# A change to a kernel

A Trainium2 kernel in raw Bass. Each change is traced through the code before it is run; then its result is given, and at the end why.

## The inputs

The reference program's inputs, by name, type and shape:

~~~text
x: float32 [2, 1024, 256]
ctx_1024: float32 [2, 77, 256]
mask_BxS2_bk0: bool [2, 77]
g_xattn: float32 [1]
g_ffn: float32 [1]
L0_xattn_W: float32 [256, 256]
L0_xattn_b: float32 [256]
L0_ffn_w_router: float32 [256, 8]
L0_ffn_fc1_w: float32 [8, 256, 512]
L0_ffn_fc2_w: float32 [8, 256, 256]
L0_ffn_gate_w: float32 [256, 512]
L0_ffn_up_w: float32 [256, 512]
L0_ffn_down_w: float32 [512, 256]
~~~

## The kernel

This version passes the check below. Parts that the changes do not touch are left out, as marked.

~~~python
import concourse.bass as bass
from concourse import mybir
from contextlib import ExitStack
F32 = mybir.dt.float32
F32R = mybir.dt.float32r
BF16 = mybir.dt.bfloat16
I32 = mybir.dt.int32
U8 = mybir.dt.uint8
ALU = mybir.AluOpType
ACT = mybir.ActivationFunctionType
X = mybir.AxisListType.X
P = 128
B, S, D = 2, 1024, 256
J = 77
E, I = 8, 256
F = 512
TOK = B * S
NT = TOK // P
TB = S // P
NG = 8
GT = NT // NG
GN = GT * P
K = D // P
FC = F // P
NS = 4
SN = TOK // NS
ST = SN // P
UNITS = NS * FC
REGION = TOK + P
PAD_ROW = E * REGION
ROW = D + 4
N_TILES = (2 * TOK + E * (P - 1)) // P
NOWHERE = 1.0e6
BIG = 1.0e30
EPS = 1e-5
SCH = 6
WCH = 3 * E
CHUNKS = SCH + WCH
SLOTS = 4
LOADS = 8
SMALL = 2 + K + K * E
NH = 2
HT = NT // NH
IN_A = 9
ORDER = list(range(SCH + 8)) + list(range(SCH + 12, CHUNKS)) + list(range(SCH + 8, SCH + 12))
def build(nc, x, ctx_t, ctx_in, mask, small, W_t, chunks, out):
    rows = nc.dram_tensor("rows", [PAD_ROW + P, ROW], F32).ap()
    parts = nc.dram_tensor("parts", [2 * TOK, D], F32).ap()
    x_v = x.rearrange("b (p t) d -> b p t d", t=TB)
    out_v = out.rearrange("b (p t) d -> b p t d", t=TB)
    parts_v = parts.rearrange("(k b p t) d -> k b p t d", k=2, b=B, t=TB)
    with ExitStack() as ctx:
        here = [16640]
        def at_byte(name, shape, dt, byte):
            return nc.alloc_sbuf_tensor_at(name, shape, dt, offset=byte)
        def sb(name, shape, dt=F32):
            n = 1
            for d in shape[1:]:
                n *= d
            n *= 2 if dt is BF16 else 1 if dt is U8 else 4
            h = at_byte(name, shape, dt, here[0])
            here[0] += (n + 31) // 32 * 32
            return h
        def sem(name):
            return ctx.enter_context(nc.semaphore(name))
        ew_hi_at = here[0]
        ew_hi = sb("ew_hi", [P, WCH, 512], F32R)
        ew_lo_at = here[0]
        ew_lo = sb("ew_lo", [P, WCH, 512], F32R)
        sw_at = here[0]
        sw_hi = sb("sw_hi", [P, SCH, 512], F32R)
        sw_lo = sb("sw_lo", [P, SCH, 512], F32R)
        acc = sb("acc", [P, NT, D])
        hrows_at = here[0]
        hrows = sb("hrows", [P, NT, ROW])
        ht_hi_at = here[0]
        ht_hi = sb("ht_hi", [P, K, TOK], F32R)
        ht_lo_at = here[0]
        ht_lo = sb("ht_lo", [P, K, TOK], F32R)
        act = sb("act", [P, 2, 512])
        act_hi = sb("act_hi", [P, 2, 512], F32R)
        act_lo = sb("act_lo", [P, 2, 512], F32R)
        sw_raw = at_byte("sw_raw", [P, SCH, 512], F32, sw_at + SCH * 2048)
        ew_raw = at_byte("ew_raw", [P, WCH, 512], F32, ew_lo_at)
        a1 = ew_hi_at + 12 * 2048
        xn = [at_byte(f"xn{i}", [P, GT, D], F32, a1 + 2048 * i) for i in range(2)]
        xt = [at_byte(f"xt{i}", [P, K, GN], F32, a1 + 4096 + 2048 * i) for i in range(2)]
        xp = [at_byte(f"xp{i}", [P, K, GN], F32, a1 + 8192 + 2048 * i) for i in range(2)]
        wt = at_byte("wt", [P, K, D], F32, a1 + 12288)
        y_sb_ = at_byte("y_ctx", [J, B, D], F32, a1 + 14336)
        yT = at_byte("yT", [P, K, B * J], F32, a1 + 16384)
        yp = at_byte("yp", [P, K, B * J], F32, a1 + 17664)
        a2 = a1 + 18944
        s_in = [at_byte(f"s_in{i}", [P, GT, J], F32, a2 + 640 * i) for i in range(2)]
# ... lines 95 to 113 left out
        before = sb("before", [P, P], BF16)
# ... lines 115 to 151 left out
        cum = sb("cum", [P, 5, E])
        turns_f = sb("turns_f", [P, 2, SLOTS])
        turns_i = sb("turns_i", [P, 2, SLOTS], I32)
        turns_n = sb("turns_n", [P, 2, SLOTS], I32)
        t_exp = sb("t_exp", [P, N_TILES])
        t_w = sb("t_w", [P, N_TILES], I32)
        t_off = sb("t_off", [P, N_TILES], I32)
        t_offf = sb("t_offf", [P, N_TILES])
        dst_tmp = sb("dst_tmp", [P, N_TILES])
        dst = sb("dst", [P, N_TILES], I32)
        w_t = sb("w_t", [P, N_TILES])
        pad_rows = sb("pad_rows", [P, ROW])
        assert here[0] <= 229376, here[0]
        bank = [ctx.enter_context(nc.psum_tensor(f"bank{i}", [P, 512], F32)) for i in range(8)]
        GU = ((bank[0], bank[1]), (bank[2], bank[3]))
        BD = (bank[4], bank[7])
        BP = (bank[1], bank[7])
        M_H, M_Y, M_A, M_X = (bank[0], bank[1]), (bank[4], bank[7]), (bank[2], bank[3]), (bank[5], bank[6])
        names = """const_i const_c const_r const_m stats1 mean1 pre1 rstd1 xn_ready yp_ps yp_r tanh_g tg_half mask_b wr_h wr_l
            xt_ps xt xp_ps xp sc_ps sc_in sc_max sc_exp eT_ps eT mt_ps s_inv coef resid stats2 mean2 pre2 pow2 rstd2 h_ready
            hT_ps ht_h ht_l lg_ps lg_read rt picked rank_ps placed wts w_sign w_tanh fields slots scattered pads tb tiles_known
            chunk_h chunk_lp chunk_lv gate_ps up_ps sil prod act_h act_l dn_ps dn_added
            xT_ps xT_h xT_l h1_ps m_sil m_prod aT_ps aT_h aT_l y2_ps y_sb dst_t dst_f w_f
            low_added done outs""".split()
        s = {n: sem(n) for n in names}
        x_in = [sem(f"x_in{g}") for g in range(NG)]
        small_in, wt_in, yT_in, y_in, mask_in = (sem(n) for n in ("small_in", "wt_in", "yT_in", "y_in", "mask_in"))
        chunk_in = [sem(f"chunk_in{i}") for i in range(CHUNKS // 2)]
        tile_in = [sem(f"tile_in{i}") for i in range(LOADS)]
        part_out = [sem(f"part_out{i}") for i in range(SLOTS)]
        low_in = [sem(f"low_in{g}") for g in range(NS)]
        high_in = [sem(f"high_in{g}") for g in range(NS)]
        def after(eng, name, value):
            if not (isinstance(value, int) and value <= 0):
                eng.wait_ge(s[name], value)
        def bc_mid(ap, n):
            return ap.unsqueeze(1).broadcast_to([ap.shape[0], n, ap.shape[1]])
        def bc_last(ap, n):
            return ap.unsqueeze(2).broadcast_to([ap.shape[0], ap.shape[1], n])
        def at(t3, i):
            return t3[:, bass.ds(i, 1), :].rearrange("p a d -> p (a d)")
        def batch_of(g):
            return g // (NG // B)
        def chunk_bufs(i):
            c = ORDER[i]
            raw_, hi_, lo_ = (sw_raw, sw_hi, sw_lo) if c < SCH else (ew_raw, ew_hi, ew_lo)
            c = c if c < SCH else c - SCH
            return raw_[:, c, :], hi_[:, c, :], lo_[:, c, :]
        def by_pool(i):
            return i < IN_A
        def chunks_at(slot_):
            return 1 if 1 <= slot_ <= IN_A else 0
        def cut_lo(eng, i):
            after(eng, "chunk_h", i + 1)
            raw_, hi_, lo_ = chunk_bufs(i)
            eng.tensor_tensor(out=lo_, in0=raw_, in1=hi_.bitcast(F32), op=ALU.subtract)\
                .then_inc(s["chunk_lp" if by_pool(i) else "chunk_lv"], 1)
        block = ctx.enter_context(nc.Block())
        @block.sync
        def _(sp):
            def load_x(g):
                b, t = g // (NG // B), GT * (g % (NG // B))
                sp.dma_start(acc[:, GT * g:GT * g + GT, :], x_v[b, :, t:t + GT, :]).then_inc(x_in[g], 16)
            load_x(0)
            sp.dma_start(sm[:], small).then_inc(small_in, 16)
            sp.dma_start(mrow[:], mask).then_inc(mask_in, 16)
            load_x(1)
            sp.wait_ge(x_in[0], 16)
            for g in range(2, NG):
                load_x(g)
            for i in range(0, CHUNKS, 2):
                c = ORDER[i]
                to = sw_raw[:, c:c + 2, :] if c < SCH else ew_raw[:, c - SCH:c - SCH + 2, :]
                sp.dma_start(to, chunks[c:c + 2].rearrange("c p n -> p c n")).then_inc(chunk_in[i // 2], 16)
            after(sp, "const_r", 6)
            sp.dma_start(rows[PAD_ROW:PAD_ROW + P, :], pad_rows[:]).then_inc(s["pads"], 16)
            after(sp, "tb", 2)
            for e in range(E):
                c = sp.value_load(cnti[0:1, 0, e:e + 1], min_val=0, max_val=TOK)
                sp.dma_start(rows[bass.ds(c + e * REGION, P), :], pad_rows[:]).then_inc(s["pads"], 16)
            after(sp, "pads", 16 * (E + 1))
            after(sp, "scattered", 16 * 2 * NT)
            after(sp, "tiles_known", 3)
            for t in range(N_TILES):
                after(sp, "xT_ps", t - LOADS + 1)
                after(sp, "w_f", t - LOADS + 1)
                off = sp.value_load(t_off[0:1, t:t + 1], min_val=0, max_val=PAD_ROW)
                sp.dma_start(hrows[:, t % LOADS, :], rows[bass.ds(off, P), :]).then_inc(tile_in[t % LOADS], 16)
            after(sp, "dn_ps", UNITS)
            for part, landed, buf in ((0, low_in, low_buf), (1, high_in, high_buf)):
                least = (TOK if part == 0 else 2 * TOK) // P // SLOTS
                n = [sp.value_load(turns_n[0:1, part, p:p + 1], min_val=16 * least, max_val=16 * N_TILES)
                     for p in range(SLOTS)]
                for p in range(SLOTS):
                    sp.wait_ge(part_out[p], n[p])
                for g in range(NS):
                    b, t = g // (NS // B), ST * (g % (NS // B))
                    sp.dma_start(buf[:, ST * g:ST * g + ST, :], parts_v[part, b, :, t:t + ST, :])\
                        .then_inc(landed[g], 16)
# ... lines 251 to 254 left out
        def _(pool):
# ... lines 256 to 262 left out
            def rstd(which, sl, ve, mv, nm, rs):
                n = sl.stop - sl.start
                pool.tensor_scalar(ve[:, sl], mv[:, sl, 1], EPS, None, ALU.add).then_inc(s["pre" + which], 1)
                pool.tensor_scalar(nm[:, sl], mv[:, sl, 0], -1.0, None, ALU.mult).then_inc(s["pre" + which], 1)
                pre[which] += 2
                pool.wait_ge(s["pre" + which], pre[which])
                return pool.tensor_tensor(out=rs[:, sl], in0=ve[:, sl], in1=half[:, 0:n], op=ALU.pow)
            def rstd_first(g0, g1):
                pool.wait_ge(s["mean1"], g1)
                rstd("1", slice(GT * g0, GT * g1), ve1, mv1, nm1, rs1).then_inc(s["rstd1"], g1 - g0)
            def norm_first(g):
                after(pool, "rstd1", g + 1)
                after(pool, "xt_ps", g - 1)
                for j in range(GT):
                    i = GT * g + j
                    pool.tensor_scalar(xn[g % 2][:, j, :], acc[:, i, :], nm1[:, i:i + 1], rs1[:, i:i + 1],
                                       ALU.add, ALU.mult).then_inc(s["xn_ready"], 1)
            def rstd_second(g):
                pool.wait_ge(s["mean2"], g + 1)
                sl = slice(GT * g, GT * g + GT)
                rstd("2", sl, ve2, mv2, nm2, rs2).then_inc(s["pow2"], 1)
                pool.wait_ge(s["pow2"], g + 1)
                pool.tensor_tensor(out=nb2[:, sl], in0=nm2[:, sl], in1=rs2[:, sl], op=ALU.mult).then_inc(s["rstd2"], 1)
            rstd_first(0, 1)
            norm_first(0)
            rstd_first(1, 2)
            pool.memset(ones[:], 1.0).then_inc(s["const_c"], 1)
            norm_first(1)
            pool.wait_ge(s["const_c"], 1)
            pool.affine_select(out=before[:], in_=ones[:], compare_op=ALU.is_gt, fill=0.0, base=0,
                               pattern=[[1, P]], channel_multiplier=-1).then_inc(s["const_c"], 1)
            for t_, step_, n_, base_, by_row in ((e_m8, 1, E, -E, 0), (e_reg, REGION, E, 0, 0),
                                                 (tix, 1, N_TILES, 0, 0), (e9, 1, E + 1, 0, 0),
                                                 (down3, -1, SLOTS, SLOTS - 1, 0)):
                pool.iota(t_[:], pattern=[[step_, n_]], base=base_, channel_multiplier=by_row,
                          allow_small_or_imprecise_dtypes=True).then_inc(s["const_c"], 1)
            pool.iota(hrows[:, :, D].rearrange("p (b t) -> p b t", b=B), pattern=[[S, B], [1, TB]], base=0,
                      channel_multiplier=TB, allow_small_or_imprecise_dtypes=True).then_inc(s["const_r"], 1)
            pool.memset(pad_rows[:, 0:D], 0.0).then_inc(s["const_r"], 1)
            pool.memset(pad_rows[:, D:D + 1], NOWHERE).then_inc(s["const_r"], 1)
            pool.memset(pad_rows[:, D + 1:ROW], 0.0).then_inc(s["const_r"], 3)
            def weigh(h):
                sl = slice(HT * h, HT * h + HT)
                after(pool, "picked", h + 1)
                pool.tensor_tensor(out=low_first[:, sl], in0=idx[:, 0, sl], in1=idx[:, 1, sl], op=ALU.subtract)\
                    .then_inc(s["wts"], 1)
                pool.tensor_tensor(out=wsm[:, 1, sl], in0=mx[:, 0, sl], in1=mx[:, 1, sl], op=ALU.subtract)\
                    .then_inc(s["wts"], 1)
                pool.wait_ge(s["wts"], 6 * h + 2)
                pool.tensor_scalar(i_low[:, sl], low_first[:, sl], 0.0, float(E), ALU.min, ALU.add).then_inc(s["wts"], 1)
                pool.tensor_scalar(wsm[:, 0, sl], low_first[:, sl], 0.0, 2.0, ALU.is_lt, ALU.mult).then_inc(s["wts"], 1)
                pool.wait_ge(s["wts"], 6 * h + 4)
                pool.tensor_tensor(out=hrows[:, sl, D + 1], in0=i_low[:, sl], in1=idx[:, 1, sl], op=ALU.add)\
                    .then_inc(s["fields"], 1)
                pool.tensor_scalar(wsm[:, 0, sl], wsm[:, 0, sl], -1.0, None, ALU.add).then_inc(s["wts"], 1)
                pool.wait_ge(s["wts"], 6 * h + 5)
                pool.tensor_tensor(out=wsm[:, 2, sl], in0=wsm[:, 0, sl], in1=wsm[:, 1, sl], op=ALU.mult)\
                    .then_inc(s["wts"], 1)
            def weight_fields(h):
                sl = slice(HT * h, HT * h + HT)
                after(pool, "tg_half", 2)
                after(pool, "w_tanh", h + 1)
                pool.tensor_scalar(hrows[:, sl, D + 2], wsm[:, 3, sl], tgh[:, 0:1], tgh[:, 0:1], ALU.mult, ALU.add)\
                    .then_inc(s["fields"], 1)
                pool.tensor_scalar(hrows[:, sl, D + 3], wsm[:, 3, sl], tgh[:, 1:2], None, ALU.mult)\
                    .then_inc(s["fields"], 1)
            def scatter(h):
                after(pool, "h_ready", HT * (h + 1))
                after(pool, "fields", 3 * (h + 1))
                after(pool, "const_r", 6)
                after(pool, "slots", h + 1)
                for n in range(2 * HT):
                    k, i = n % 2, n // 2
                    pool.indirect_dma_start(
                        out=rows, out_offset=bass.IndirectOffsetOnAxis(ap=slot[:, h, k, i:i + 1], axis=0),
                        in_=hrows[:, HT * h + i, :], in_offset=None, bounds_check=PAD_ROW - 1, oob_is_err=False,
                    ).then_inc(s["scattered"], 16)
            done = 0
            for t in range(NG + 2):
                if t in (1, 2, 3):
                    rstd_first(2 * t, 2 * t + 2)
                if 2 <= t + 1 < NG:
                    norm_first(t + 1)
                if 0 <= t - 2 < NG:
                    rstd_second(t - 2)
                for i in range(done, done + chunks_at(t)):
                    cut_lo(pool, i)
                done += chunks_at(t)
            weigh(0)
            weight_fields(0)
            scatter(0)
            weigh(1)
            weight_fields(1)
            scatter(1)
            for t in range(N_TILES):
                after(pool, "dst_f", t + 1)
                after(pool, "y_sb", t + 1)
                pool.indirect_dma_start(
                    out=parts, out_offset=bass.IndirectOffsetOnAxis(ap=dst[:, t:t + 1], axis=0),
                    in_=y_out[:, t % SLOTS, :], in_offset=None, bounds_check=2 * TOK - 1, oob_is_err=False,
                ).then_inc(part_out[t % SLOTS], 16)
        @block.scalar
        def _(a):
            a.dma_start(wt[:], W_t).then_inc(wt_in, 16)
            a.dma_start(yT[:], ctx_t).then_inc(yT_in, 16)
            a.dma_start(y_sb_[:], ctx_in).then_inc(y_in, 16)
            def hi(out_, in_, name):
                return a.activation(out_, in_, ACT.Identity).then_inc(s[name], 1)
            def cut_hi(i):
                a.wait_ge(chunk_in[i // 2], 16)
                if i == IN_A:
                    after(a, "mt_ps", NG)
                if i == CHUNKS - 4:
                    after(a, "tiles_known", 3)
                hi(chunk_bufs(i)[1], chunk_bufs(i)[0], "chunk_h")
            a.wait_ge(small_in, 16)
            a.activation(tg[:], sm[:, 0:2], ACT.Tanh).then_inc(s["tanh_g"], 1)
            hi(wr[:, :, 0:E], wr_raw, "wr_h")
            def context_relu():
                after(a, "yp_ps", 1)
                for o in range(K):
                    a.activation(yp[:, o, :], bank[7][:, o * B * J:(o + 1) * B * J], ACT.Relu, bias=bcol[:, o:o + 1])\
                        .then_inc(s["yp_r"], 1)
            def copy_xt(g):
                after(a, "xt_ps", g + 1)
                after(a, "xp_ps", K * (g - 1))
                hi(xt[g % 2][:], bank[0][:], "xt")
            def project_relu(g):
                after(a, "sc_ps", g - 1)
                for o in range(K):
                    after(a, "xp_ps", K * g + o + 1)
                    a.activation(xp[g % 2][:, o, :], BP[o][:, 0:GN], ACT.Relu, bias=bcol[:, o:o + 1])\
                        .then_inc(s["xp"], 1)
            def softmax_exp(g):
                after(a, "sc_max", g + 1)
                for j in range(GT):
                    i = GT * g + j
                    a.activation(s_in[g % 2][:, j, :], s_in[g % 2][:, j, :], ACT.Exp, bias=s_max[:, i:i + 1],
                                 accum_out=s_sum[:, i:i + 1]).then_inc(s["sc_exp"], 1)
            def copy_eT(g):
                after(a, "eT_ps", g + 1)
                after(a, "mt_ps", g - 1)
                hi(eT[g % 2][:], bank[3][0:J, 0:GN], "eT")
            def norm_second(g):
                after(a, "rstd2", g + 1)
                for j in range(GT):
                    i = GT * g + j
                    a.activation(hrows[:, i, 0:D], acc[:, i, :], ACT.Identity, bias=nb2[:, i:i + 1],
                                 scale=rs2[:, i:i + 1]).then_inc(s["h_ready"], 1)
            def turn_h(g):
                after(a, "hT_ps", g + 1)
                hi(ht_hi[:, :, g * GN:(g + 1) * GN], bank[5][:].rearrange("p (k n) -> p k n", k=K), "ht_h")
            def silu(n):
                after(a, "gate_ps", n + 1)
                after(a, "act_l", n - 1)
                a.activation(act[:, n % 2, :], GU[n % 2][0][:], ACT.Silu).then_inc(s["sil"], 1)
            def silu_hi(n):
                after(a, "prod", n + 1)
                after(a, "dn_ps", n - 1)
                hi(act_hi[:, n % 2, :], act[:, n % 2, :], "act_h")
            def weight_tanh(h):
                sl = slice(HT * h, HT * h + HT)
                after(a, "wts", 6 * (h + 1))
                a.activation(wsm[:, 3, sl], wsm[:, 2, sl], ACT.Tanh, scale=0.5).then_inc(s["w_tanh"], 1)
# ... lines 427 to 447 left out
            copy_eT(NG - 1)
            cut_hi(IN_A - 2)
            norm_second(NG - 2)
            turn_h(NG - 2)
            silu(1)
            silu_hi(0)
            cut_hi(IN_A - 1)
            norm_second(NG - 1)
            weight_tanh(0)
# ... lines 457 to 459 left out
            silu_hi(2)
            i = IN_A
            for n in range(3, UNITS - 1):
                silu(n)
                for i in range(i, min(i + 2, CHUNKS)):
                    cut_hi(i)
                i = min(i + 1, CHUNKS)
                silu_hi(n)
                if n == 6:
                    weight_tanh(1)
            def m_x(t, p):
                after(a, "xT_ps", t + 1)
                after(a, "h1_ps", t - 1)
                hi(m_xt_hi[:, p, :], M_X[p][:, 0:D], "xT_h")
            def m_silu(t, p):
                after(a, "h1_ps", t + 1)
                after(a, "aT_ps", t - 1)
                a.activation(act[:, p, 0:I], M_H[p][:, 0:I], ACT.Silu).then_inc(s["m_sil"], 1)
            def m_a(t, p):
                after(a, "aT_ps", t + 1)
                after(a, "y2_ps", t - 1)
                hi(act_hi[:, p, 0:I], M_A[p][:, 0:I], "aT_h")
            def m_y(t, p):
                after(a, "y2_ps", t + 1)
                after(a, "w_f", t + 1)
                if t >= SLOTS:
                    a.wait_ge(part_out[t % SLOTS], 16 * (t // SLOTS))
                a.activation(y_out[:, t % SLOTS, :], M_Y[p][:, 0:D], ACT.Identity, scale=w_t[:, t:t + 1])\
                    .then_inc(s["y_sb"], 1)
# ... lines 489 to 514 left out
        def _(v):
            TT, TS, STT = v.tensor_tensor, v.tensor_scalar, v.scalar_tensor_tensor
            def lo(out_, in_, hi_, name):
                return TT(out_, in_, hi_.bitcast(F32), ALU.subtract).then_inc(s[name], 1)
            def stats_first(g):
                v.wait_ge(x_in[g], 16)
                for j in range(GT):
                    v.bn_stats(st1[:, GT * g + j, :], acc[:, GT * g + j, :]).then_inc(s["stats1"], 1)
                v.wait_ge(s["stats1"], GT * g + GT)
                for j in range(GT):
                    ins = v.bn_aggr(mv1[:, GT * g + j, :], st1[:, GT * g + j, :])
                ins.then_inc(s["mean1"], 1)
            def softmax_in(g):
                after(v, "sc_ps", g + 1)
                after(v, "eT_ps", g - 1)
                TT(s_in[g % 2][:], bank[2][:, 0:GT * J].rearrange("p (t j) -> p t j", t=GT),
                   bc_mid(mbias[:, batch_of(g), :], GT), ALU.add).then_inc(s["sc_in"], 1)
                after(v, "sc_in", g + 1)
                v.tensor_reduce(s_max[:, GT * g:GT * g + GT], s_in[g % 2][:], X, ALU.max, negate=True)\
                    .then_inc(s["sc_max"], 1)
            def softmax_out(g):
                sl = slice(GT * g, GT * g + GT)
                after(v, "sc_exp", GT * (g + 1))
                v.reciprocal(s_inv[:, sl], s_sum[:, sl]).then_inc(s["s_inv"], 1)
                after(v, "s_inv", g + 1)
                TS(s_coef[:, sl], s_inv[:, sl], tg[:, 0:1], None, ALU.mult).then_inc(s["coef"], 1)
            def residual(g):
                after(v, "mt_ps", g + 1)
                after(v, "coef", g + 1)
                for j in range(GT):
                    i = GT * g + j
                    STT(out=acc[:, i, :], in0=bank[4][:, j * D:j * D + D], scalar=s_coef[:, i:i + 1], in1=acc[:, i, :],
                        op0=ALU.mult, op1=ALU.add).then_inc(s["resid"], 1)
            def stats_second(g):
                for j in range(GT):
                    after(v, "resid", GT * g + j + 1)
                    v.bn_stats(st2[:, GT * g + j, :], acc[:, GT * g + j, :]).then_inc(s["stats2"], 1)
                after(v, "stats2", GT * g + GT)
                for j in range(GT):
                    ins = v.bn_aggr(mv2[:, GT * g + j, :], st2[:, GT * g + j, :])
                ins.then_inc(s["mean2"], 1)
            def turn_h(g):
                after(v, "ht_h", g + 1)
                sl = slice(g * GN, (g + 1) * GN)
                lo(ht_lo[:, :, sl], bank[5][:].rearrange("p (k n) -> p k n", k=K), ht_hi[:, :, sl], "ht_l")
            def product(n):
                after(v, "sil", n + 1)
                after(v, "up_ps", n + 1)
                TT(act[:, n % 2, :], act[:, n % 2, :], GU[n % 2][1][:], ALU.mult).then_inc(s["prod"], 1)
            def product_lo(n):
                after(v, "act_h", n + 1)
                after(v, "dn_ps", n - 1)
                lo(act_lo[:, n % 2, :], act[:, n % 2, :], act_hi[:, n % 2, :], "act_l")
            def add_down(g):
                after(v, "dn_ps", FC * g + FC)
                for j in range(ST):
                    i = ST * g + j
                    STT(out=acc[:, i, :], in0=BD[j // 2][:, (j % 2) * D:(j % 2) * D + D], scalar=tg[:, 1:2],
                        in1=acc[:, i, :], op0=ALU.mult, op1=ALU.add).then_inc(s["dn_added"], 1)
            stats_first(0)
            stats_first(1)
            v.wait_ge(mask_in, 16)
            TS(mbias[:], mrow[:], -BIG, None, ALU.mult).then_inc(s["mask_b"], 1)
            after(v, "wr_h", 1)
            lo(wr[:, :, E:2 * E], wr_raw, wr[:, :, 0:E], "wr_l")
            after(v, "tanh_g", 1)
            TS(tgh[:, 0:1], tg[:, 1:2], 0.5, None, ALU.mult).then_inc(s["tg_half"], 1)
            TS(tgh[:, 1:2], tg[:, 1:2], -1.0 / TOK, None, ALU.mult).then_inc(s["tg_half"], 1)
            n = {"rt": 0, "tb": 0}
            def then(ins, name="rt"):
                ins.then_inc(s[name], 1)
                n[name] += 1
                v.wait_ge(s[name], n[name])
            def read_logits(h):
                after(v, "lg_ps", (NG // NH) * (h + 1))
                lp = bank[6][:, HT * h * 2 * E:HT * (h + 1) * 2 * E].rearrange("p (t e) -> p t e", e=2 * E)
                v.tensor_copy(lgx[:], lp).then_inc(s["lg_read"], 1)
            def top(h, k):
                sl = slice(HT * h, HT * h + HT)
                then(v.tensor_reduce(mx[:, k, sl], lg[:], X, ALU.max))
                then(TT(qa[:], lg[:], bc_last(mx[:, k, sl], E), ALU.is_equal))
                then(TT(qa[:], qa[:], bc_mid(e_m8[:], HT), ALU.mult))
                then(v.tensor_reduce(idx[:, k, sl], qa[:], X, ALU.min))
                then(TT(oh[:, k], bc_mid(e_m8[:], HT), bc_last(idx[:, k, sl], E), ALU.is_equal))
            def first_choice(h):
                after(v, "lg_read", h + 1)
                then(TT(lg[:], lgx[:, :, 0:E], lgx[:, :, E:2 * E], ALU.add))
                top(h, 0)
            def second_choice(h):
                sl = slice(HT * h, HT * h + HT)
                then(STT(out=lg[:], in0=oh[:, 0], scalar=-BIG, in1=lg[:], op0=ALU.mult, op1=ALU.add))
                top(h, 1)
                TT(pick[:, sl, :], oh[:, 0], oh[:, 1], ALU.add).then_inc(s["picked"], 1)
            def slots(h, ps):
                after(v, "rank_ps", h + 1)
                rk = ps[:, 0:HT * E].rearrange("p (t e) -> p t e", e=E)
                TT(place[:], rk, bc_mid(e_reg[:], HT), ALU.add).then_inc(s["placed"], 1)
                after(v, "placed", h + 1)
                then(TT(q[:].rearrange("p k t e -> p k (t e)"), oh[:].rearrange("p k t e -> p k (t e)"),
                        bc_mid(place[:].rearrange("p t e -> p (t e)"), 2), ALU.mult))
                then(v.tensor_reduce(slotf[:], q[:], X, ALU.add))
                v.tensor_copy(slot[:, h], slotf[:]).then_inc(s["slots"], 1)
            for t in range(NG):
                if 0 <= t - 2:
                    residual(t - 2)
                    stats_second(t - 2)
                if 0 <= t - 1:
                    if t == 1:
                        after(v, "mask_b", 1)
                    softmax_in(t - 1)
                if t in (0, 1, 2):
                    stats_first(2 * t + 2)
                    stats_first(2 * t + 3)
                if 0 <= t - 1:
                    softmax_out(t - 1)
                if 0 <= t - 3:
                    turn_h(t - 3)
            after(v, "const_c", 7)
            read_logits(0)
            residual(NG - 2)
            stats_second(NG - 2)
            softmax_in(NG - 1)
            turn_h(NG - 3)
            first_choice(0)
            second_choice(0)
            softmax_out(NG - 1)
            residual(NG - 1)
            stats_second(NG - 1)
            turn_h(NG - 2)
            product(0)
            product_lo(0)
            slots(0, bank[7])
            product(1)
            product_lo(1)
            turn_h(NG - 1)
            product(2)
            product_lo(2)
            read_logits(1)
            first_choice(1)
            product(3)
            second_choice(1)
            product_lo(3)
            product(4)
            product_lo(4)
            add_down(0)
            slots(1, bank[5])
            v.tensor_copy(cnt[:], bank[5][:, HT * E:(HT + 1) * E]).then_inc(s["tb"], 1)
            product(5)
            product_lo(5)
            cut_lo(v, IN_A + 0)
            n["tb"] = 1
            v.wait_ge(s["tb"], 1)
            then(v.tensor_copy(cnti[:, 0, :], cnt[:]), "tb")
            then(TS(cnti[:, 1, :], cnt[:], float(P - 1), None, ALU.add), "tb")
            then(TS(cnti[:, 2, :], cnti[:, 1, :], 7, None, ALU.arith_shift_right), "tb")
            then(v.tensor_copy(cum[:, 0, :], cnti[:, 2, :]), "tb")
            product(6)
            for i, d in enumerate((1, 2, 4)):
                v.tensor_copy(cum[:, i + 1, 0:d], cum[:, i, 0:d]).then_inc(s["tb"], 1)
                n["tb"] += 1
                then(TT(cum[:, i + 1, d:E], cum[:, i, d:E], cum[:, i, 0:E - d], ALU.add), "tb")
            for k in range(2):
                TS(turns_f[:, k, :], down3[:], cum[:, 3, E - 2 + k:E - 1 + k], None, ALU.add).then_inc(s["tb"], 1)
            n["tb"] += 2
            product_lo(6)
            cut_lo(v, IN_A + 1)
            cut_lo(v, IN_A + 2)
            v.wait_ge(s["tb"], n["tb"])
            then(v.tensor_copy(turns_i[:], turns_f[:]), "tb")
            TS(turns_n[:], turns_i[:], 2, 4, ALU.arith_shift_right, ALU.logical_shift_left).then_inc(s["tiles_known"], 1)
            then(TT(cmp9[:, :, 0:E], bc_mid(cum[:, 3, :], N_TILES), bc_last(tix[:], E), ALU.is_le), "tb")
            then(v.tensor_reduce(t_exp[:], cmp9[:, :, 0:E], X, ALU.add), "tb")
            TS(t_w[:], t_exp[:], float(E - 1), None, ALU.min).then_inc(s["tiles_known"], 1)
            then(TT(cum[:, 4, :], cum[:, 3, :], cum[:, 0, :], ALU.subtract), "tb")
            product(7)
            then(STT(out=cum[:, 2, :], in0=cum[:, 4, :], scalar=-float(P), in1=e_reg[:], op0=ALU.mult, op1=ALU.add), "tb")
            v.memset(cmp9b[:, :, E], float(PAD_ROW)).then_inc(s["tb"], 1)
            n["tb"] += 1
            then(STT(out=cmp9b[:, :, 0:E], in0=bc_last(tix[:], E), scalar=float(P), in1=bc_mid(cum[:, 2, :], N_TILES),
                     op0=ALU.mult, op1=ALU.add), "tb")
            product_lo(7)
            cut_lo(v, IN_A + 3)
            then(TT(cmp9[:], bc_mid(e9[:], N_TILES), bc_last(t_exp[:], E + 1), ALU.is_equal), "tb")
            then(TT(cmp9b[:], cmp9b[:], cmp9[:], ALU.mult), "tb")
            then(v.tensor_reduce(t_offf[:], cmp9b[:], X, ALU.add), "tb")
            v.tensor_copy(t_off[:], t_offf[:]).then_inc(s["tiles_known"], 1)
            i = IN_A + 4
            for u in range(8, UNITS - 1):
                product(u)
                product_lo(u)
                if u % FC == 1:
                    add_down(u // FC - 1)
                for i in range(i, min(i + (1 if u % FC == 1 else 3), CHUNKS)):
                    cut_lo(v, i)
                i = min(i + 1, CHUNKS)
            def m_x(t, p):
                after(v, "xT_h", t + 1)
                lo(m_xt_lo[:, p, :], M_X[p][:, 0:D], m_xt_hi[:, p, :], "xT_l")
            def m_dst(t):
                i = t % LOADS
                v.wait_ge(tile_in[i], 16 * (t // LOADS + 1))
                TS(dst_tmp[:, t:t + 1], hrows[:, i, D + 1:D + 2], t_exp[:, t:t + 1], float(TOK),
                   ALU.not_equal, ALU.mult).then_inc(s["dst_t"], 1)
                after(v, "dst_t", t + 1)
                TT(dst[:, t:t + 1], dst_tmp[:, t:t + 1], hrows[:, i, D:D + 1], ALU.add).then_inc(s["dst_f"], 1)
                STT(out=w_t[:, t:t + 1], in0=dst_tmp[:, t:t + 1], scalar=hrows[:, i, D + 3:D + 4],
                    in1=hrows[:, i, D + 2:D + 3], op0=ALU.mult, op1=ALU.add).then_inc(s["w_f"], 1)
            def m_prod(t, p):
                after(v, "m_sil", t + 1)
                TT(act[:, p, 0:I], act[:, p, 0:I], M_H[p][:, I:2 * I], ALU.mult).then_inc(s["m_prod"], 1)
            def m_a(t, p):
                after(v, "aT_h", t + 1)
                lo(act_lo[:, p, 0:I], M_A[p][:, 0:I], act_hi[:, p, 0:I], "aT_l")
            product(UNITS - 1)
            m_x(0, 0)
            m_x(1, 1)
            product_lo(UNITS - 1)
            m_dst(0)
            m_prod(0, 0)
            m_dst(1)
            m_prod(1, 1)
            m_x(2, 0)
            m_a(0, 0)
            add_down(NS - 1)
            m_x(3, 1)
            m_dst(2)
            m_dst(3)
            for t in range(2, N_TILES):
                m_prod(t, t % 2)
                m_a(t - 1, 1 - t % 2)
                if t + 2 < N_TILES:
                    m_x(t + 2, t % 2)
                    m_dst(t + 2)
            m_a(N_TILES - 1, (N_TILES - 1) % 2)
            after(v, "dn_added", ST * NS)
            for g in range(NS):
                sl = slice(ST * g, ST * g + ST)
                v.wait_ge(low_in[g], 16)
                TT(acc[:, sl, :], acc[:, sl, :], low_buf[:, sl, :], ALU.add).then_inc(s["low_added"], 1)
            for g in range(NS):
                sl = slice(ST * g, ST * g + ST)
                v.wait_ge(high_in[g], 16)
                after(v, "low_added", g + 1)
                TT(acc[:, sl, :], acc[:, sl, :], high_buf[:, sl, :], ALU.add).then_inc(s["done"], 1)
        @block.tensor
        def _(pe):
            both = lambda h, l, *ix: (h[ix], l[ix])
            full_ = slice(None)
            def mm3(ps, lhs, rhs, n, first=True, last=True, lone=True):
                i, total, ins = 0, 3 * n, None
                for k in range(n):
                    (lh, ll), (rh, rl) = lhs(k), rhs(k)
                    for a, b in ((lh, rh), (lh, rl), (ll, rh)):
                        ins = pe.matmul(ps, a, b, start=first and i == 0, stop=last and i == total - 1,
                                        skip_group_check=not lone)
                        i += 1
                return ins
            pe.wait_ge(wt_in, 16)
            pe.wait_ge(yT_in, 16)
# ... lines 774 to 779 left out
            def turn_x(g):
                after(pe, "xn_ready", GT * (g + 1))
                after(pe, "xt", g)
                for k in range(K):
                    for j in range(GT):
                        ins = pe.transpose(bank[0][:, k * GN + j * P:k * GN + j * P + P],
                                           xn[g % 2][:, j, k * P:(k + 1) * P], ident[:])
                ins.then_inc(s["xt_ps"], 1)
            def project(g):
                after(pe, "xt", g + 1)
                after(pe, "xp", K * g)
                for o in range(K):
                    for k in range(K):
                        ins = pe.matmul(BP[o][:, 0:GN], wt[:, k, o * P:o * P + P], xt[g % 2][:, k, :],
                                        start=k == 0, stop=k == K - 1)
                    ins.then_inc(s["xp_ps"], 1)
            def scores(g):
                after(pe, "xp", K * (g + 1))
                after(pe, "sc_in", g)
                b = batch_of(g)
                for j in range(GT):
                    for k in range(K):
                        ins = pe.matmul(bank[2][:, j * J:(j + 1) * J], xp[g % 2][:, k, j * P:j * P + P],
                                        yp[:, k, b * J:(b + 1) * J], start=k == 0, stop=k == K - 1)
                ins.then_inc(s["sc_ps"], 1)
            def turn_e(g):
                after(pe, "sc_exp", GT * (g + 1))
                after(pe, "eT", g)
                for j in range(GT):
                    ins = pe.transpose(bank[3][0:J, j * P:(j + 1) * P], s_in[g % 2][:, j, :], ident[:])
                ins.then_inc(s["eT_ps"], 1)
            def matched(g):
                after(pe, "eT", g + 1)
                after(pe, "resid", GT * g)
                b = batch_of(g)
                for j in range(GT):
                    ins = pe.matmul(bank[4][:, j * D:j * D + D], eT[g % 2][:, j * P:j * P + P], y_sb_[:, b, :],
                                    start=True, stop=True)
                ins.then_inc(s["mt_ps"], 1)
            def turn_h(g):
                after(pe, "h_ready", GT * (g + 1))
                after(pe, "ht_l", g)
                for k in range(K):
                    for j in range(GT):
                        ins = pe.transpose(bank[5][:, k * GN + j * P:k * GN + j * P + P],
                                           hrows[:, GT * g + j, k * P:(k + 1) * P], ident[:])
                ins.then_inc(s["hT_ps"], 1)
            def router(g):
                after(pe, "ht_l", g + 1)
                for j in range(GT):
                    i = GT * g + j
                    at_ = i * 2 * E
                    for k in range(K):
                        pe.matmul(bank[6][:, at_:at_ + 2 * E], ht_hi[:, k, i * P:(i + 1) * P], wr[:, k, :],
                                  start=k == 0, stop=False, skip_group_check=True)
                        ins = pe.matmul(bank[6][:, at_:at_ + E], ht_lo[:, k, i * P:(i + 1) * P], wr[:, k, 0:E],
                                        start=False, stop=k == K - 1, skip_group_check=True)
                ins.then_inc(s["lg_ps"], 1)
            def rank(h, ps):
                after(pe, "picked", h + 1)
                last = h == NH - 1
                here_ = HT * h
                pe.matmul(ps[:, 0:HT * E], before[:], pick[:, here_:here_ + HT, :].rearrange("p t e -> p (t e)"),
                          start=True, stop=False, skip_group_check=True)
                for j in range(here_ + HT if last else HT - 1):
                    t0 = max(0, j + 1 - here_)
                    t1 = HT + 1 if last else HT
                    ins = pe.matmul(ps[:, t0 * E:t1 * E].rearrange("p (t e) -> p t e", e=E), ones[:],
                                    bc_mid(pick[:, j, :], t1 - t0), start=False, stop=t1 == t0 + 1,
                                    skip_group_check=True)
                ins.then_inc(s["rank_ps"], 1)
            def gate_up(n):
                g, f = n // FC, n % FC
                after(pe, "ht_l", (SN // GN) * (g + 1))
                after(pe, "chunk_lp", 4)
                after(pe, "prod", n - 1)
                for ps, c, name in ((GU[n % 2][0], 0, "gate_ps"), (GU[n % 2][1], 2, "up_ps")):
                    mm3(ps[:], lambda k: both(sw_hi, sw_lo, full_, c + k, slice(f * P, f * P + P)),
                        lambda k: both(ht_hi, ht_lo, full_, k, slice(g * SN, (g + 1) * SN)), K).then_inc(s[name], 1)
            def down(n):
                g, f = n // FC, n % FC
                after(pe, "chunk_lp", SCH)
                after(pe, "act_l", n + 1)
                if f == 0:
                    after(pe, "dn_added", ST * g)
                for j in range(ST):
                    ins = mm3(BD[j // 2][:, (j % 2) * D:(j % 2) * D + D],
                              lambda k: both(act_hi, act_lo, full_, n % 2, slice(j * P, j * P + P)),
                              lambda k: both(sw_hi, sw_lo, full_, 4 + f // 2, slice((f % 2) * D, (f % 2) * D + D)),
                              1, first=f == 0 and j % 2 == 0, last=f == FC - 1, lone=False)
                ins.then_inc(s["dn_ps"], 1)
            for t in range(NG):
                turn_x(t)
                if t == 1:
                    pe.wait_ge(y_in, 16)
                if t == 4:
                    after(pe, "wr_l", 1)
                if 0 <= t - 1:
                    scores(t - 1)
                if 0 <= t - 4:
                    router(t - 4)
                if t == 0:
                    after(pe, "yp_r", K)
                project(t)
                if 0 <= t - 1:
                    turn_e(t - 1)
                if 0 <= t - 3:
                    turn_h(t - 3)
                if 0 <= t - 1:
                    matched(t - 1)
            scores(NG - 1)
            turn_h(NG - 3)
            after(pe, "xp", K * NG)
            gate_up(0)
            after(pe, "lg_read", 1)
            router(NG - 4)
            turn_e(NG - 1)
            router(NG - 3)
            matched(NG - 1)
            turn_h(NG - 2)
            after(pe, "eT", NG)
            gate_up(1)
            after(pe, "const_c", 2)
            rank(0, bank[7])
            router(NG - 2)
            gate_up(2)
            turn_h(NG - 1)
            after(pe, "resid", NT)
            after(pe, "placed", 1)
            down(0)
            router(NG - 1)
            for n in range(3, UNITS - 1):
                gate_up(n)
                down(n - 2)
                if n == 5:
                    rank(1, bank[5])
            def m_turn_x(t, p):
                i = t % LOADS
                pe.wait_ge(tile_in[i], 16 * (t // LOADS + 1))
                after(pe, "xT_l", t - 1)
                for k in range(K):
                    ins = pe.transpose(M_X[p][:, k * P:(k + 1) * P], hrows[:, i, k * P:(k + 1) * P], ident[:])
                ins.then_inc(s["xT_ps"], 1)
            def expert_of(t):
                return nc.values_load(t_w[0:1, bass.ds(t, 1)], engines=(mybir.EngineType.PE,), min_val=0,
                                      max_val=E - 1, skip_runtime_bounds_check_because="t_w is held to 0..E-1")
            def weights(e, c, lo_, hi_):
                return tuple(at(w, 3 * e + c)[:, lo_:hi_] for w in (ew_hi, ew_lo))
            def m_up(t, p, e):
                after(pe, "xT_l", t + 1)
                after(pe, "m_prod", t - 1)
                mm3(M_H[p][:], lambda k: both(m_xt_hi, m_xt_lo, full_, p, slice(k * P, k * P + P)),
                    lambda k: weights(e, k, 0, 512), K).then_inc(s["h1_ps"], 1)
            def m_turn_a(t, p):
                after(pe, "m_prod", t + 1)
                after(pe, "aT_l", t - 1)
                for k in range(K):
                    ins = pe.transpose(M_A[p][:, k * P:(k + 1) * P], act[:, p, k * P:(k + 1) * P], ident[:])
                ins.then_inc(s["aT_ps"], 1)
            def m_down(t, p, e):
                after(pe, "aT_l", t + 1)
                after(pe, "y_sb", t - 1)
                mm3(M_Y[p][:, 0:D], lambda k: both(act_hi, act_lo, full_, p, slice(k * P, k * P + P)),
                    lambda k: weights(e, 2, k * D, k * D + D), K).then_inc(s["y2_ps"], 1)
            after(pe, "slots", NH)
            after(pe, "tb", 1)
            gate_up(UNITS - 1)
            m_turn_x(0, 0)
            m_turn_x(1, 1)
            down(UNITS - 3)
            after(pe, "chunk_lp", IN_A)
            after(pe, "chunk_lv", CHUNKS - IN_A)
            after(pe, "prod", UNITS - 1)
            after(pe, "tiles_known", 3)
            e = [expert_of(0)]
            m_up(0, 0, e[0])
            down(UNITS - 2)
            e.append(expert_of(1))
            m_up(1, 1, e[1])
            down(UNITS - 1)
            m_turn_x(2, 0)
            m_turn_a(0, 0)
            m_turn_x(3, 1)
            e.append(expert_of(2))
            m_up(2, 0, e[2])
            after(pe, "dn_added", ST * NS)
            for t in range(2, N_TILES):
                p = t % 2
                m_turn_a(t - 1, 1 - p)
                if t + 2 < N_TILES:
                    m_turn_x(t + 2, p)
                m_down(t - 2, p, e[t - 2])
                if t + 1 < N_TILES:
                    e.append(expert_of(t + 1))
                    m_up(t + 1, 1 - p, e[t + 1])
            m_turn_a(N_TILES - 1, (N_TILES - 1) % 2)
            for t in (N_TILES - 2, N_TILES - 1):
                m_down(t, t % 2, e[t])
def kernel(**inputs):
    import numpy as _np
    import concourse.bacc as _bacc
    from concourse import mybir as _mybir
    from concourse.bass_utils import run_bass_kernel_spmd as _run
    get = lambda name: _np.ascontiguousarray(inputs[name])
    nc = _bacc.Bacc("TRN2", target_bir_lowering=False, num_devices=1)
    ctx = get("ctx_1024")
    by_part = lambda a: a.reshape(a.shape[0] // P, P, -1).transpose(1, 0, 2)
    small = _np.concatenate([
        _np.broadcast_to(get("g_xattn").reshape(1, 1), (P, 1)), _np.broadcast_to(get("g_ffn").reshape(1, 1), (P, 1)),
        get("L0_xattn_b").reshape(K, P).T, by_part(get("L0_ffn_w_router")).reshape(P, K * E)], axis=1)
    up = lambda a: a.reshape(-1, P, 512)
    down = lambda a: a.reshape(-1, 2, P, D).transpose(0, 2, 1, 3).reshape(-1, P, 512)
    fc1, fc2 = get("L0_ffn_fc1_w"), get("L0_ffn_fc2_w")
    ew = _np.concatenate([fc1.reshape(E, K, P, 512), down(fc2).reshape(E, 1, P, 512)], axis=1).reshape(WCH, P, 512)
    arrays = {
        "x": get("x"),
        "ctx_t": by_part(ctx.transpose(2, 0, 1).reshape(D, B * J)),
        "ctx": ctx.transpose(1, 0, 2),
        "mask": _np.broadcast_to(get("mask_BxS2_bk0")[None], (P, B, J)),
        "small": small,
        "W_t": by_part(get("L0_xattn_W").T),
        "chunks": _np.concatenate([up(get("L0_ffn_gate_w")), up(get("L0_ffn_up_w")), down(get("L0_ffn_down_w")), ew]),
    }
    arrays = {f"in_{name}": _np.ascontiguousarray(a) for name, a in arrays.items()}
    args = [nc.dram_tensor(name, a.shape, _mybir.dt.from_np(a.dtype), kind="ExternalInput").ap()
            for name, a in arrays.items()]
    args.append(nc.dram_tensor("out_0", (2, 1024, 256), _mybir.dt.float32, kind="ExternalOutput").ap())
    build(nc, *args)
    r = _run(nc, [arrays], core_ids=[0])
    return r.results[0]["out_0"]
~~~

## The check

Each version is built for the chip and then run in the instruction-level simulator with its race detector on. The run must end, and the outputs must be finite and agree with the reference within bounds. A version can fail by a data race, a semaphore race, a deadlock, NaN or inf, wrong values, a read of memory that it has not written, or a refusal by the build. The simulator fills memory that was never written with NaN and refuses most reads of bytes that still belong to an earlier tile.

## Change 1, to the kernel above

~~~diff
--- before.py
+++ after.py
@@ -42,6 +42,8 @@
 NH = 2
 HT = NT // NH
 IN_A = 9
+BY_POOL = 11
+LATER = {5: 1, 6: 2, 7: 1, 8: 2, 9: 1, 10: 3, 11: 3, 12: 2, 13: 1, 14: 3}
 ORDER = list(range(SCH + 8)) + list(range(SCH + 12, CHUNKS)) + list(range(SCH + 8, SCH + 12))
 def build(nc, x, ctx_t, ctx_in, mask, small, W_t, chunks, out):
     rows = nc.dram_tensor("rows", [PAD_ROW + P, ROW], F32).ap()
@@ -198,7 +200,7 @@
             c = c if c < SCH else c - SCH
             return raw_[:, c, :], hi_[:, c, :], lo_[:, c, :]
         def by_pool(i):
-            return i < IN_A
+            return i < BY_POOL
         def chunks_at(slot_):
             return 1 if 1 <= slot_ <= IN_A else 0
         def cut_lo(eng, i):
@@ -332,6 +334,8 @@
                 after(pool, "const_r", 6)
                 after(pool, "slots", h + 1)
                 for n in range(2 * HT):
+                    if h == 0 and n in (5, 12):
+                        cut_lo(pool, IN_A + (n > 5))
                     k, i = n % 2, n // 2
                     pool.indirect_dma_start(
                         out=rows, out_offset=bass.IndirectOffsetOnAxis(ap=slot[:, h, k, i:i + 1], axis=0),
@@ -614,6 +618,10 @@
                         bc_mid(place[:].rearrange("p t e -> p (t e)"), 2), ALU.mult))
                 then(v.tensor_reduce(slotf[:], q[:], X, ALU.add))
                 v.tensor_copy(slot[:, h], slotf[:]).then_inc(s["slots"], 1)
+            def cut_later(u):
+                first = BY_POOL + sum(m for w, m in LATER.items() if w < u)
+                for i in range(first, first + LATER.get(u, 0)):
+                    cut_lo(v, i)
             for t in range(NG):
                 if 0 <= t - 2:
                     residual(t - 2)
@@ -656,12 +664,12 @@
             product_lo(3)
             product(4)
             product_lo(4)
+            product(5)
             add_down(0)
             slots(1, bank[5])
             v.tensor_copy(cnt[:], bank[5][:, HT * E:(HT + 1) * E]).then_inc(s["tb"], 1)
-            product(5)
             product_lo(5)
-            cut_lo(v, IN_A + 0)
+            cut_later(5)
             n["tb"] = 1
             v.wait_ge(s["tb"], 1)
             then(v.tensor_copy(cnti[:, 0, :], cnt[:]), "tb")
@@ -677,8 +685,7 @@
                 TS(turns_f[:, k, :], down3[:], cum[:, 3, E - 2 + k:E - 1 + k], None, ALU.add).then_inc(s["tb"], 1)
             n["tb"] += 2
             product_lo(6)
-            cut_lo(v, IN_A + 1)
-            cut_lo(v, IN_A + 2)
+            cut_later(6)
             v.wait_ge(s["tb"], n["tb"])
             then(v.tensor_copy(turns_i[:], turns_f[:]), "tb")
             TS(turns_n[:], turns_i[:], 2, 4, ALU.arith_shift_right, ALU.logical_shift_left).then_inc(s["tiles_known"], 1)
@@ -693,20 +700,17 @@
             then(STT(out=cmp9b[:, :, 0:E], in0=bc_last(tix[:], E), scalar=float(P), in1=bc_mid(cum[:, 2, :], N_TILES),
                      op0=ALU.mult, op1=ALU.add), "tb")
             product_lo(7)
-            cut_lo(v, IN_A + 3)
+            cut_later(7)
             then(TT(cmp9[:], bc_mid(e9[:], N_TILES), bc_last(t_exp[:], E + 1), ALU.is_equal), "tb")
             then(TT(cmp9b[:], cmp9b[:], cmp9[:], ALU.mult), "tb")
             then(v.tensor_reduce(t_offf[:], cmp9b[:], X, ALU.add), "tb")
             v.tensor_copy(t_off[:], t_offf[:]).then_inc(s["tiles_known"], 1)
-            i = IN_A + 4
             for u in range(8, UNITS - 1):
                 product(u)
-                product_lo(u)
                 if u % FC == 1:
                     add_down(u // FC - 1)
-                for i in range(i, min(i + (1 if u % FC == 1 else 3), CHUNKS)):
-                    cut_lo(v, i)
-                i = min(i + 1, CHUNKS)
+                product_lo(u)
+                cut_later(u)
             def m_x(t, p):
                 after(v, "xT_h", t + 1)
                 lo(m_xt_lo[:, p, :], M_X[p][:, 0:D], m_xt_hi[:, p, :], "xT_l")
@@ -876,8 +880,6 @@
                     after(pe, "wr_l", 1)
                 if 0 <= t - 1:
                     scores(t - 1)
-                if 0 <= t - 4:
-                    router(t - 4)
                 if t == 0:
                     after(pe, "yp_r", K)
                 project(t)
@@ -885,6 +887,8 @@
                     turn_e(t - 1)
                 if 0 <= t - 3:
                     turn_h(t - 3)
+                if 0 <= t - 4:
+                    router(t - 4)
                 if 0 <= t - 1:
                     matched(t - 1)
             scores(NG - 1)
@@ -947,8 +951,8 @@
             m_turn_x(0, 0)
             m_turn_x(1, 1)
             down(UNITS - 3)
-            after(pe, "chunk_lp", IN_A)
-            after(pe, "chunk_lv", CHUNKS - IN_A)
+            after(pe, "chunk_lp", BY_POOL)
+            after(pe, "chunk_lv", CHUNKS - BY_POOL)
             after(pe, "prod", UNITS - 1)
             after(pe, "tiles_known", 3)
             e = [expert_of(0)]
~~~

### Trace

1. The diff, hunk by hunk.
 - Constants: BY_POOL = 11, and a table LATER keyed by unit.
 - `by_pool(i)`: the owner boundary moves from 9 to 11, so cuts 9 and 10 count on `chunk_lp`, not `chunk_lv`.
 - Pool `scatter`: two `cut_lo(pool, ...)` calls inside the h = 0 loop, touching the `ew_lo` and `ew_hi` chunks.
 - Vector: new `cut_later(u)`; `product(5)` moves above `add_down(0)` and `slots(1, bank[5])`; single cuts are replaced by `cut_later`; in the tail loop `add_down` moves between `product(u)` and `product_lo(u)`.
 - Tensor: `router(t - 4)` moves below `turn_h(t - 3)`; the waits on `chunk_lp` and `chunk_lv` take BY_POOL.

2. Is every chunk cut exactly once? CHUNKS = 6 + 24 = 30. Pool cuts 0..8 in its first loop (`chunks_at` gives 1 for t = 1..9, and t runs 0..9). In `scatter(0)`, n covers 0..15: n = 5 gives IN_A + False = 9, and n = 12 gives 10. The guard `h == 0` keeps the second scatter out. Pool's total is 11. LATER sums to 1+2+1+2+1+3+3+2+1+3 = 19, and 11 + 19 = 30. Vector calls `cut_later` at 5, 6, 7 and then 8..14 (UNITS − 1 = 15), which are all its keys. First trip u = 5: first = 11, cut 11. Middle u = 10: 11 + 7 = 18, cuts 18..20. Last u = 14: 11 + 16 = 27, cuts 27..29. PE's waits of 11 and 19 can be met only by all cuts of each engine.

3. Could a semaphore be fed by two engines? `.then_inc(s["chunk_lp" if by_pool(i) else "chunk_lv"], 1)`: i < 11 is issued by Pool alone and i ≥ 11 by Vector alone. Earlier thresholds, 4 in `gate_up` and SCH in `down`, lie below the new increments. A single producer feeds each.

4. Can Pool stick at its new waits? Cut 9 needs `chunk_h` ≥ 10 and cut 10 needs 11. Scalar issues cuts 9 and 10 in its n = 3 trip, after `silu(3)`. That needs `gate_ps` 4 and `act_l` 2. `gate_up(3)` needs `prod` 2, `ht_l` 2 and `chunk_lp` 4; PE before it has `down(0)`, which needs `chunk_lp` 6 and `placed` 1, and `router(NG - 1)`, which needs `ht_l` 8. Pool has completed the feeding work (nine cuts, all `rstd_second`) before `weigh(0)`. `weight_tanh(0)` precedes n = 3 on Scalar. Lines 457 to 459 of Scalar are left out and nothing is guessed about them; the diff does not touch them. Cut 9 on Scalar also needs `mt_ps` 8, which comes from `matched(7)`, before PE's `gate_up(1)`.
 What does anyone await from Pool afterwards? Scalar's `weight_tanh(1)` at n = 6 waits for `wts` 12, made by `weigh(1)` after `scatter(0)`. The new cuts need only Scalar's n = 3, so the chain runs forward.

5. Are the Pool operands sound? ORDER[9] = 9 and ORDER[10] = 10, so these are `ew` chunks 3 and 4. `ew_raw` sits at `ew_lo_at`, so the cut is in place, element for element, in SBUF. Pool already cuts i = 6..8 of the same buffers with the same instruction. Raw data arrived before Scalar's cut, since `cut_hi` waits for `chunk_in[i // 2]` and `chunk_h` follows; the high half is ordered by that same wait. The indirect DMAs on either side read `hrows` and `slot`, not these bytes. PE reads them only behind `chunk_lp` 11. The Trainium skill's SBUF page says that a Vector instruction with two SBUF inputs blocks against a Pool instruction reading SBUF until one finishes, which costs time, not correctness.

6. Do Vector's new cut positions wait on Scalar work that itself waits on Vector? Scalar's trip n issues cuts 9 + 2(n − 3) and the next one.
 - u = 5 needs cut 11, trip 4; u = 6 needs 13, trip 5; u = 7 needs 14, trip 5.
 - u = 8 needs 16, trip 6; u = 10 needs 20, trip 8; u = 11 needs 23, trip 10; u = 12 needs 25, trip 11.
 - u = 13 needs 26, trip 11; u = 14 needs 29, trip 13.
 Each trip is no later than u, and `product_lo(u)` already waited for `act_h` u + 1, which Scalar emits at the end of trip u. Every such wait is therefore already met. Cut 26 on Scalar holds for `tiles_known` 3; Vector emits the third after `cut_later(7)`, before u = 8, and cut 14 precedes 26 on Scalar. No cycle here.

7. Does `product(5)` before `add_down(0)` close a loop? It needs `sil` 6 and `up_ps` 6. `silu(5)` needs `act_l` 4, supplied by `product_lo(3)`. PE's n = 5 trip is `gate_up(5)`, `down(3)`, `rank(1, bank[5])`. `gate_up(5)` needs `prod` 4 and `ht_l` 4, both earlier. Then `add_down(0)` waits for `dn_ps` 4, from `down(3)`, which needs `act_l` 4: present. `slots(1)` waits for `rank_ps` 2, whose `picked` 2 was given earlier. PE's `down(4)`, in trip 6, wants `dn_added` 4 and `act_l` 5; neither precedes anything Vector needs at this place.
 Bytes: `product(5)` rewrites `act[:, 1]`; its former reader `product_lo(3)` counted in `act_l` 4, which `silu(5)` awaited. `silu_hi(5)` may now run earlier, yet it waits for `dn_ps` 4, so `act_hi[:, 1]` is free of `down(3)`. `product_lo(5)` waits likewise.

8. Tail loop: u = 9 puts `add_down(1)` before `product_lo(9)`. It waits for `dn_ps` 8, `down(7)` in PE trip 9, needing `act_l` 8 from `product_lo(7)`; done. u = 13 waits for `dn_ps` 12, `down(11)`, `act_l` 12; done at u = 11. `down(8)` and `down(12)` still wait for `dn_added` 8 and 12 before restarting banks 4 and 7. A PSUM collision between the adder and a restart is closed by `after(pe, "dn_added", ST * g)`.

9. Router move. `router(t - 4)` waits for `ht_l` t − 3, and `turn_h(t - 3)` already waits for `ht_l` t − 3. For t = 4 both want 1; for t = 7 both want 4. The source, Vector's `turn_h(t - 4)`, is in Vector's step t − 1, needing PE's `turn_h(t - 4)` of step t − 1. So nothing waits backwards.
 What loses the earlier wait? `project(t)` and `turn_e(t - 1)` now run without `ht_l`. `project` writes banks 1 and 7 under `after(pe, "xp", K * g)`; `turn_e` writes bank 3 under `eT` g; `turn_h` writes bank 5 under its own `ht_l`. Each is covered by itself. Does bank 6 see an interloper? `project`, `turn_e` and `turn_h` target 1, 7, 3 and 5, so router groups remain sequential in bank 6. The `wr_l` wait at t = 4 still precedes the first router. `after(pe, "lg_read", 1)` still separates routers 0..3 from router 4.

10. Python names: the removed `i = IN_A + 4` was used only by the removed loop; `cut_later` is defined before its calls. Removed Vector cuts 9 and 10 had carried waits on `chunk_h` 10 and 11; the following cut 11 waits for 12, which covers both. Lines 95 to 113 hide some scratch addresses; Scalar's writes into `ew_hi` keep their order and guards.

11. Weighing: no race, cycle or miscount was found. The riskiest new access is Pool's in-place cut of `ew` chunks 3 and 4 amid the scatter, closed by `after(eng, "chunk_h", i + 1)` before it and `after(pe, "chunk_lp", BY_POOL)` after it. The forecast is a pass, with the small remaining doubt in the hidden layout lines.

Verdict before the run: it passes the check (chance of passing: 91 in 100).

### Result

The version passed the check.

## Why change 1 passed

A near version deadlocked:

~~~text
DeadlockException: Deadlock detected!
simulate(): machine quiescent with 18 timeline(s) still parked — deadlock:
  core 0 I-1293: parked on SemWait { wait: SyncWait { sync_type: semaphore, id: 175, ant_name: Some("y_sb"), wait_mode: sem_ge_imm, wait_value: Some(1), wait_reg: None }, receive_overhead_ns: 8 }
  core 0 I-1806: parked on SemWait { wait: SyncWait { sync_type: semaphore, id: 168, ant_name: Some("h1_ps"), wait_mode: sem_ge_imm, wait_value: Some(1), wait_reg: None }, receive_overhead_ns: 8 }
[cut]
~~~

From that version to this one:

~~~diff
--- before.py
+++ after.py
@@ -335,6 +335,6 @@
                 after(pool, "slots", h + 1)
                 for n in range(2 * HT):
-                    if h == 0 and n in (8, 20):
-                        cut_lo(pool, IN_A + (n > 8))
+                    if h == 0 and n in (5, 12):
+                        cut_lo(pool, IN_A + (n > 5))
                     k, i = n % 2, n // 2
                     pool.indirect_dma_start(
~~~

The easiest place to break is the placement of Pool's two late cuts in `scatter`. The loop is `for n in range(2 * HT):` with HT = 16 // 2 = 8, so n runs 0 to 15. `if h == 0 and n in (5, 12):` hits both values, cuts 9 and 10 are issued, and `chunk_lp` reaches 9 + 2 = 11, exactly what `after(pe, "chunk_lp", BY_POOL)` demands.

The near version tested `n in (8, 20)`. n = 20 never occurs, so cut 10 was never issued and `chunk_lp` stopped at 10. PE then waits for 11 ahead of `m_up(0, 0, e[0])`, so `h1_ps` is never raised. The message shows that effect: a wait for `h1_ps` ≥ 1 (likely Scalar's `m_silu(0, 0)`) and one for `y_sb` ≥ 1 (likely Pool's first `parts` DMA). The PE wait itself is not in the printed part, so its place in the chain is likely, drawn from the code.

The rule comes from the code: a threshold is met only if each counted increment lies on a trip that runs. The differing lines are that condition and its `cut_lo` call alone.

The trace in hindsight. The forecast was right. Step 2 decided it: it ran "n covers 0..15" and tied n = 5 and n = 12 to cuts 9 and 10, giving 11 from Pool and 19 from Vector, 30 in all. Recounted, these hold, as do the trip numbers in step 6 and the thresholds in steps 4, 7, 8 and 9. Step 11 named Pool's cut and the `BY_POOL` wait, the same place where the near version hung. The pass settles for the simulator the doubt over hidden layout lines (step 11) and over Scalar's left-out lines (step 4); the chip was not run.

To carry over. When counted work is moved onto chosen trips of a loop, check each trip number against the loop's range and recount the semaphore total against the waiter's threshold.
